# A change to a kernel

A Trainium2 kernel in Tile. Each change is traced through the code before it is run; then its result is given, and at the end why.

## The reference

~~~python
import numpy as np
import jax
import jax.numpy as jnp
def _softmax(x, axis=-1):
    return jax.nn.softmax(x, axis=axis)
def _gelu(x):
    return jax.nn.gelu(x, approximate=True)
def _silu(x):
    return jax.nn.silu(x)
def _sigmoid(x):
    return jax.nn.sigmoid(x)
def _layernorm(x, axis=-1, eps=1e-05):
    m = jnp.mean(x, axis=axis, keepdims=True)
    v = jnp.var(x, axis=axis, keepdims=True)
    return (x - m) / jnp.sqrt(v + eps)
def _scatter_add(tgt, idx, src, axis=0):
    return tgt.at[idx].add(src)
def _segment_sum(src, seg, n):
    return jax.ops.segment_sum(src, seg, n)
kernel_name = 'mk_recurrent_d1_jaxref_r8_0623eb'
def setup_inputs(seed: int=0):
    np.random.seed(seed)
    _w = jnp.asarray
    def _L0_attn_setup():
        import jax, jax.numpy as jnp
        import numpy as np
        B, S, H = (8, 128, 128)
        HEADS = 8
        HD = H // HEADS
        LAMBDA_INIT = 0.8
        LN_EPS = 1e-05
        key = jax.random.key(seed)
        ks = jax.random.split(key, 16)
        xavier = float(np.sqrt(6.0 / (H + H)))
        inp = {'hidden_states': jax.random.normal(ks[0], (B, S, H), dtype=jnp.float32), 'Wq': jax.random.uniform(ks[1], (H, H), jnp.float32, -xavier, xavier), 'bq': jnp.zeros((H,), jnp.float32), 'Wk': jax.random.uniform(ks[2], (H, H), jnp.float32, -xavier, xavier), 'bk': jnp.zeros((H,), jnp.float32), 'Wv': jax.random.uniform(ks[3], (H, H), jnp.float32, -xavier, xavier), 'bv': jnp.zeros((H,), jnp.float32), 'Wo': jax.random.uniform(ks[4], (H, H), jnp.float32, -xavier, xavier), 'bo': jnp.zeros((H,), jnp.float32), 'lambda_q1': 0.02 * jax.random.normal(ks[5], (HD,), jnp.float32), 'lambda_k1': 0.02 * jax.random.normal(ks[6], (HD,), jnp.float32), 'lambda_q2': 0.02 * jax.random.normal(ks[7], (HD,), jnp.float32), 'lambda_k2': 0.02 * jax.random.normal(ks[8], (HD,), jnp.float32), 'ln_w': jnp.ones((H,), jnp.float32), 'ln_b': jnp.zeros((H,), jnp.float32)}
        return inp
    _L0_attn_in = _L0_attn_setup()
    def _L0_ffn_setup():
        import jax, jax.numpy as jnp
        import numpy as np
        HIDDEN = 128
        NUM_EXPERTS = 8
        TOP_K = 2
        B, S = (2, 256)
        key = jax.random.key(seed)
        k1, k2, k3, k4, k5 = jax.random.split(key, 5)
        d, dff, E = (HIDDEN, 4 * HIDDEN, NUM_EXPERTS)
        x = jax.random.normal(k1, (B, S, d), dtype=jnp.float32)
        W1 = jax.random.normal(k2, (E, d, dff), dtype=jnp.float32) * (1.0 / np.sqrt(d))
        b1 = jax.random.normal(k3, (E, dff), dtype=jnp.float32) * 0.01
        W2 = jax.random.normal(k4, (E, dff, d), dtype=jnp.float32) * (1.0 / np.sqrt(dff))
        b2 = jax.random.normal(k5, (E, d), dtype=jnp.float32) * 0.01
        return {'x': x, 'W1': W1, 'b1': b1, 'W2': W2, 'b2': b2}
    _L0_ffn_in = _L0_ffn_setup()
    _d = {'L0_attn_hidden_states': _L0_attn_in['hidden_states'], 'L0_attn_Wq': _L0_attn_in['Wq'], 'L0_attn_bq': _L0_attn_in['bq'], 'L0_attn_Wk': _L0_attn_in['Wk'], 'L0_attn_bk': _L0_attn_in['bk'], 'L0_attn_Wv': _L0_attn_in['Wv'], 'L0_attn_bv': _L0_attn_in['bv'], 'L0_attn_Wo': _L0_attn_in['Wo'], 'L0_attn_bo': _L0_attn_in['bo'], 'L0_attn_lambda_q1': _L0_attn_in['lambda_q1'], 'L0_attn_lambda_k1': _L0_attn_in['lambda_k1'], 'L0_attn_lambda_q2': _L0_attn_in['lambda_q2'], 'L0_attn_lambda_k2': _L0_attn_in['lambda_k2'], 'L0_attn_ln_w': _L0_attn_in['ln_w'], 'L0_attn_ln_b': _L0_attn_in['ln_b'], 'L0_ffn_W1': _L0_ffn_in['W1'], 'L0_ffn_b1': _L0_ffn_in['b1'], 'L0_ffn_W2': _L0_ffn_in['W2'], 'L0_ffn_b2': _L0_ffn_in['b2']}
    _x0 = _d['L0_attn_hidden_states']
    _d['L0_attn_hidden_states'] = jax.random.normal(jax.random.fold_in(jax.random.key(seed), 1), (8, 512, 128), dtype=_x0.dtype)
    del _x0
    return _d
def reference(L0_attn_hidden_states, L0_attn_Wq, L0_attn_bq, L0_attn_Wk, L0_attn_bk, L0_attn_Wv, L0_attn_bv, L0_attn_Wo, L0_attn_bo, L0_attn_lambda_q1, L0_attn_lambda_k1, L0_attn_lambda_q2, L0_attn_lambda_k2, L0_attn_ln_w, L0_attn_ln_b, L0_ffn_W1, L0_ffn_b1, L0_ffn_W2, L0_ffn_b2):
    def _L0_attn_ref(hidden_states, Wq, bq, Wk, bk, Wv, bv, Wo, bo, lambda_q1, lambda_k1, lambda_q2, lambda_k2, ln_w, ln_b):
        import jax, jax.numpy as jnp
        import numpy as np
        B, S, H = (8, 128, 128)
        HEADS = 8
        HD = H // HEADS
        LAMBDA_INIT = 0.8
        LN_EPS = 1e-05
        b, s, h = hidden_states.shape
        q = hidden_states @ Wq + bq
        k = hidden_states @ Wk + bk
        v = hidden_states @ Wv + bv
        q = q.reshape(b, s, HEADS, HD).transpose(0, 2, 1, 3)
        k = k.reshape(b, s, HEADS, HD).transpose(0, 2, 1, 3)
        v = v.reshape(b, s, HEADS, HD).transpose(0, 2, 1, 3)
        scores = jnp.einsum('bhqd,bhkd->bhqk', q, k) / jnp.sqrt(jnp.float32(HD))
        attn = jax.nn.softmax(scores, axis=-1)
        half = HEADS // 2
        v1 = jnp.concatenate([v[:, :half], v[:, :half]], axis=1)
        v2 = jnp.concatenate([v[:, half:], v[:, half:]], axis=1)
        out1 = jnp.einsum('bhqk,bhkd->bhqd', attn, v1)
        out2 = jnp.einsum('bhqk,bhkd->bhqd', attn, v2)
        lam1 = jnp.exp(jnp.sum(lambda_q1 * lambda_k1))
        lam2 = jnp.exp(jnp.sum(lambda_q2 * lambda_k2))
        lam = lam1 - lam2 + LAMBDA_INIT
        attn_out = out1 - lam * out2
        attn_out = attn_out.transpose(0, 2, 1, 3).reshape(b, s, h)
        mu = jnp.mean(attn_out, axis=-1, keepdims=True)
        var = jnp.var(attn_out, axis=-1, keepdims=True)
        normed = (attn_out - mu) / jnp.sqrt(var + LN_EPS) * ln_w + ln_b
        attn_out = (1.0 - LAMBDA_INIT) * normed
        return attn_out @ Wo + bo
    def _L0_ffn_ref(x, W1, b1, W2, b2):
        import jax, jax.numpy as jnp
        import numpy as np
        HIDDEN = 128
        NUM_EXPERTS = 8
        TOP_K = 2
        B, S = (2, 256)
        Bm, Sm, d = x.shape
        E = W1.shape[0]
        x_flat = x.reshape(-1, d)
        h = jnp.mod(x_flat[:, :TOP_K].sum(axis=1).astype(jnp.int32), E)
        sel = jnp.stack([h, jnp.mod(h + 1, E)], axis=1)
        def step(acc, params):
            e, W1e, b1e, W2e, b2e = params
            w = jnp.any(sel == e, axis=1).astype(x.dtype) / TOP_K
            y = jnp.maximum(x_flat @ W1e + b1e, 0.0) @ W2e + b2e
            return (acc + w[:, None] * y, None)
        init = jnp.zeros_like(x_flat)
        out_flat, _ = jax.lax.scan(step, init, (jnp.arange(E), W1, b1, W2, b2))
        return out_flat.reshape(Bm, Sm, d)
    x = L0_attn_hidden_states
    xn = _layernorm(x, axis=-1)
    s = _L0_attn_ref(xn, L0_attn_Wq, L0_attn_bq, L0_attn_Wk, L0_attn_bk, L0_attn_Wv, L0_attn_bv, L0_attn_Wo, L0_attn_bo, L0_attn_lambda_q1, L0_attn_lambda_k1, L0_attn_lambda_q2, L0_attn_lambda_k2, L0_attn_ln_w, L0_attn_ln_b)
    g = _silu(_L0_ffn_ref(xn, L0_ffn_W1, L0_ffn_b1, L0_ffn_W2, L0_ffn_b2))
    x = x + s * g
    return x
_drawn_inputs = setup_inputs
def setup_inputs(seed=0):
    import zlib
    import numpy as np
    out = dict(_drawn_inputs(seed))
    spreads = {'L0_attn_bq': (0.0, 0.8),
     'L0_attn_bk': (0.0, 2.0),
     'L0_attn_bv': (0.0, 0.1),
     'L0_attn_bo': (0.0, 0.301),
     'L0_attn_ln_w': (1.0, 0.6),
     'L0_attn_ln_b': (0.0, 0.8)}
    factors = {'L0_attn_lambda_q1': 64.0,
     'L0_attn_lambda_k1': 45.911,
     'L0_attn_lambda_q2': 64.0,
     'L0_attn_lambda_k2': 64.0,
     'L0_ffn_b1': 42.798,
     'L0_ffn_b2': 31.351}
    for name, (base, spread) in spreads.items():
        noise = np.random.default_rng([zlib.crc32(name.encode()), seed]).standard_normal(out[name].shape)
        drawn = base * np.exp(spread * noise) if base else spread * noise
        out[name] = jnp.asarray(drawn.astype(out[name].dtype))
    for name, factor in factors.items():
        out[name] = (out[name] * factor).astype(out[name].dtype)
    return out
~~~

## The kernel

This version passes the check below. Parts that the changes do not touch are left out, as marked.

~~~python
# ... lines 1 to 5 stand in the diff
from concourse.masks import make_identity
from concourse._compat import with_exitstack
F32 = mybir.dt.float32
F16 = mybir.dt.float16
BF = mybir.dt.bfloat16
I32 = mybir.dt.int32
AF = mybir.ActivationFunctionType
ALU = mybir.AluOpType
AX = mybir.AxisListType
PSUM = bass.MemoryType.PSUM
P = 128
NB = 8
S = 512
D = 128
NH = 8
HD = 16
NJ = 4
NT = NB * NJ
E = 8
FF = 512
NFC = FF // P
EPS = 1e-5
LAMBDA_INIT = 0.8
NU = (NT * P + E * (P - 1)) // P
NUP = 40
# ... lines 31 to 40 stand in the diff
    tc: tile.TileContext,
    x, Wq, bq, Wk, bk, Wv, bv, Wo, bo, lq1, lk1, lq2, lk2, ln_w, ln_b,
# ... lines 43 to 50 stand in the diff
    scr_y = nc.dram_tensor("scr_y", [NU * P, D], F32, kind="Internal").ap()
    scr_e = nc.dram_tensor("scr_e", [E + 1, P, REC], F32, kind="Internal").ap()
    cst = ctx.enter_context(tc.tile_pool(name="cst", bufs=1))
    res = ctx.enter_context(tc.tile_pool(name="res", bufs=1))
    wk2 = ctx.enter_context(tc.tile_pool(name="wk2", bufs=2))
    wk3 = ctx.enter_context(tc.tile_pool(name="wk3", bufs=3))
    epool = ctx.enter_context(tc.tile_pool(name="epool", bufs=8))
    wpool = ctx.enter_context(tc.tile_pool(name="wpool", bufs=3))
    p_sc = ctx.enter_context(tc.tile_pool(name="p_sc", bufs=2, space=PSUM))
    p_mx = ctx.enter_context(tc.tile_pool(name="p_mx", bufs=2, space=PSUM))
    p_av = ctx.enter_context(tc.tile_pool(name="p_av", bufs=1, space=PSUM))
    p_h = ctx.enter_context(tc.tile_pool(name="p_h", bufs=1, space=PSUM))
    p_m = ctx.enter_context(tc.tile_pool(name="p_m", bufs=2, space=PSUM))
    def mtile(name, shape=None, dt=F32):
        return p_m.tile(shape or [P, 512], dt, tag="m", name=name)
    def const(name, shape, dt=F32):
# ... lines 67 to 101 stand in the diff
    nc.vector.tensor_copy(ident16, ident)
    iota_i = const("iota_i", [P, P], I32)
    nc.gpsimd.iota(iota_i, pattern=[[1, P]], base=0, channel_multiplier=0)
    iota_f = const("iota_f", [P, P])
    nc.vector.tensor_copy(iota_f, iota_i)
    iota_b = const("iota_b", [P, P], BF)
    nc.vector.tensor_copy(iota_b, iota_i)
    pid_i = const("pid_i", [P, 1], I32)
    nc.gpsimd.iota(pid_i, pattern=[[0, 1]], base=0, channel_multiplier=1)
    pid_f = const("pid_f", [P, 1])
    nc.vector.tensor_copy(pid_f, pid_i)
    upper = const("upper", [P, P], BF)
    nc.vector.tensor_scalar(upper, iota_f, pid_f, None, op0=ALU.is_gt)
    ones16 = const("ones16", [P, P], BF)
    nc.vector.memset(ones16, 1.0)
    mhalf = const("mhalf", [P, NT])
    nc.gpsimd.memset(mhalf, -0.5)
    wqp = const("wqp", [P, HD, NH])
    wkp = const("wkp", [P, HD, NH])
    nc.vector.tensor_scalar(
        wqp, wq_sb.rearrange("p (h d) -> p d h", d=HD), 0.25, None, op0=ALU.mult
    )
    nc.vector.tensor_copy(wkp, wk_sb.rearrange("p (h d) -> p d h", d=HD))
    wqp = wqp.rearrange("p d h -> p (d h)")
    wkp = wkp.rearrange("p d h -> p (d h)")
    identp = const("identp", [P, HD, NH])
    nc.vector.tensor_copy(identp, ident.rearrange("p (h d) -> p d h", d=HD))
    pb = mtile("ps_b")
    nc.tensor.matmul(
        pb[:, :2], lhsT=identp.rearrange("p d h -> p (d h)"), rhs=qkb, start=True, stop=True
    )
    qkbp = const("qkbp", [P, 2])
    nc.vector.tensor_scalar(qkbp[:, 0:1], pb[:, 0:1], 0.25, None, op0=ALU.mult)
    nc.vector.tensor_copy(qkbp[:, 1:2], pb[:, 1:2])
    lprod = const("lprod", [P, 2, HD])
    for i in range(2):
        nc.vector.tensor_mul(lprod[:, i, :], lam_in[:, 2 * i, :], lam_in[:, 2 * i + 1, :])
    lsum = const("lsum", [P, 2])
    nc.vector.tensor_reduce(lsum, lprod, AX.X, ALU.add)
    lexp = const("lexp", [P, 2])
    nc.scalar.activation(lexp, lsum, AF.Exp)
    nlam = const("nlam", [P, 1])
    nc.vector.tensor_sub(nlam, lexp[:, 1:2], lexp[:, 0:1])
    nc.vector.tensor_scalar(nlam, nlam, LAMBDA_INIT, None, op0=ALU.subtract)
    wvm = const("wvm", [P, D // 2])
    nc.vector.scalar_tensor_tensor(
        wvm, wv_sb[:, D // 2:], nlam, wv_sb[:, :D // 2], op0=ALU.mult, op1=ALU.add
    )
    bvm = const("bvm", [P, D // 2])
    nc.vector.scalar_tensor_tensor(
        bvm, bv_bc[:, D // 2:], nlam, bv_bc[:, :D // 2], op0=ALU.mult, op1=ALU.add
    )
    NST = 3
    qst = [const(f"qst{i}", [P, NH, S], BF) for i in range(NST)]
    kst = [const(f"kst{i}", [P, NH, S], BF) for i in range(NST)]
    vag = [const(f"vag{i}", [P, NJ, 4, 32]) for i in range(NB)]
# ... lines 158 to 172 stand in the diff
            nc.vector.bn_stats(st[:, j, :], src[:, j, :])
        for j in range(NJ):
# ... lines 175 to 194 stand in the diff
        nc.sync.dma_start(
            scr_x[b * NJ * P:(b + 1) * NJ * P].rearrange("(j p) d -> p j d", p=P),
# ... lines 197 to 203 stand in the diff
        xT = wk2.tile([P, S], F32, tag="xT", name=f"xT{b}")
        nc.scalar.copy(xT, tr)
        yield
        for w, bi, scr in ((wqp, 0, scr_q), (wkp, 1, scr_k)):
            ps = mtile(f"ps_qk{b}_{bi}")
# ... lines 209 to 233 stand in the diff
            nc.tensor.matmul(
                pv[:, j * 64:(j + 1) * 64], lhsT=xT[:, j * P:(j + 1) * P], rhs=wvm,
                start=True, stop=True,
            )
        nc.vector.tensor_tensor(
            vag[b][:, :, :, 0:HD],
            pv[:, :NJ * 64].rearrange("p (j h d) -> p j h d", j=NJ, d=HD),
            bvm.rearrange("p (h d) -> p h d", d=HD).unsqueeze(1).to_broadcast([P, NJ, 4, HD]),
            op=ALU.add,
# ... lines 243 to 254 stand in the diff
        mx = wk2.tile([P, 4 * NJ], F32, tag="mx", name=f"mx{gm}")
        for h in range(4 * g, 4 * g + 4):
            for j in range(NJ):
                ps = p_mx.tile([P, S], F32, tag="mx", name=f"ps_mx{b}_{h}_{j}")
                nc.tensor.matmul(
                    ps, lhsT=qs[0:96, h, j * P:(j + 1) * P], rhs=ks[0:96, h, :],
                    start=True, stop=True,
                )
                i = (h % 4) * NJ + j
                nc.vector.tensor_reduce(mx[:, i:i + 1], ps, AX.X, ALU.max)
                if h % 4 == 3 and j == NJ - 1:
                    break
                yield
        nm = wk2.tile([P, 2, 4 * NJ], BF, tag="nmx", name=f"nmx{gm}")
        nc.vector.tensor_scalar(nm[:, 0, :], mx, -1.0, None, op0=ALU.mult)
        nc.vector.scalar_tensor_tensor(
            nm[:, 1, :], mx, -1.0, nm[:, 0, :], op0=ALU.mult, op1=ALU.subtract
        )
        tp = mtile(f"ps_nm{gm}", [P, P], BF)
        nc.tensor.transpose(tp[0:32, :], nm.rearrange("p r c -> p (r c)"), ident16)
        nt = wk2.tile([32, P], BF, tag="nt", name=f"nt{gm}")
        nc.vector.tensor_copy(nt, tp[0:32, :])
        nc.sync.dma_start(scr_m[gm].rearrange("r c p -> (r c) p"), nt)
        nc.sync.dma_start(
            qs[96:98, 4 * g:4 * g + 4, :].rearrange("p h s -> p (h s)"),
            scr_m[gm].rearrange("r c p -> r (c p)"),
        )
        yield
    aS = {}
    def attention(gm):
        b, g = gm // 2, gm % 2
        qs, ks, va = qst[b % NST], kst[b % NST], vag[b]
        if True:
            av = p_av.tile([P, S], F32, tag="av", name=f"ps_av{b}_{g}")
            for c in range(NJ):
                es = []
                for jh in range(4):
                    h = 4 * g + jh
                    ps = p_sc.tile([P, S], F32, tag="sc", name=f"ps_sc{b}_{h}_{c}")
                    nc.tensor.matmul(
                        ps, lhsT=ks[0:98, h, c * P:(c + 1) * P], rhs=qs[0:98, h, :],
                        start=True, stop=True,
                    )
                    e = epool.tile([P, S], F32, tag="e", name=f"e{b}_{h}_{c}")
                    nc.scalar.activation(e, ps, AF.Exp)
                    es.append(e)
                    yield
# ... lines 302 to 306 left out
            avs = wk2.tile([P, S], F32, tag="avs", name=f"avs{b}_{g}")
            nc.scalar.copy(avs, av)
            fill.append(attn_out(b, g, avs))
    def attn_out(b, g, avs):
        tr = mtile(f"ps_a{b}_{g}")
        for j in range(NJ):
            nc.tensor.transpose(tr[:, j * P:(j + 1) * P], avs[:, j * P:(j + 1) * P], ident)
        tv = tr.rearrange("p (j h c) -> p j h c", j=NJ, c=32)
        rd = wk2.tile([P, NJ, 4], F32, tag="rd", name=f"rd{b}_{g}")
        nc.vector.reciprocal(rd, tv[:, :, :, HD])
        if g == 0:
            aS[b] = wk2.tile([P, NJ, D], F32, tag="aS", name=f"aS{b}")
        a = aS[b]
        nc.vector.tensor_tensor(
            a[:, :, g * 64:(g + 1) * 64].rearrange("p j (h d) -> p j h d", d=HD),
            tv[:, :, :, 0:HD], rd.unsqueeze(3).to_broadcast([P, NJ, 4, HD]), op=ALU.mult,
        )
        yield
# ... lines 325 to 331 stand in the diff
            nc.tensor.transpose(tr[:, j * P:(j + 1) * P], an[:, j, :], ident)
        aT = wk2.tile([P, S], F32, tag="aT", name=f"aT{b}")
        nc.scalar.copy(aT, tr)
        yield
        po = mtile(f"ps_o{b}")
        for j in range(NJ):
            nc.tensor.matmul(
                po[:, j * P:(j + 1) * P], lhsT=aT[:, j * P:(j + 1) * P], rhs=wop,
                start=True, stop=True,
            )
        s_sb = wk2.tile([P, NJ, D], F32, tag="an", name=f"s{b}")
        nc.vector.tensor_tensor(
            s_sb, po.rearrange("p (j d) -> p j d", d=D),
            bop.unsqueeze(1).to_broadcast([P, NJ, D]), op=ALU.add,
        )
        nc.sync.dma_start(scr_s[b], s_sb)
        yield
    osc = 0.5 * (1.0 - LAMBDA_INIT)
    wop = const("wop", [P, D])
    bop = const("bop", [P, D])
    def out_proj_setup():
        nc.vector.tensor_scalar(
            wop, wo_sb, lnwb[:, 0:1], osc, op0=ALU.mult, op1=ALU.mult
        )
        lb = const("lb", [P, P])
        nc.vector.tensor_scalar(
            lb, lnwb[:, 1:2].to_broadcast([P, P]), osc, None, op0=ALU.mult
        )
        ps = mtile("ps_bo")
        nc.tensor.matmul(ps[:, :D], lhsT=lb, rhs=wo_sb, start=True, stop=True)
# ... lines 362 to 413 stand in the diff
                nc.sync.dma_start(scr_e[E], rec)
# ... lines 415 to 421 stand in the diff
        tf = const("ff" + tag, [P, n])
        nc.vector.tensor_copy(tf, ti)
        gt = const("fg" + tag, [P, n])
        nc.vector.tensor_tensor(gt, tf, src, op=ALU.is_gt)
        nc.vector.tensor_sub(tf, tf, gt)
        return tf
    def routing():
        sg = const("sg", [P, NT])
        nc.vector.tensor_scalar(sg, s01, 0.0, None, op0=ALU.is_ge)
        nc.vector.tensor_scalar(sg, sg, 2.0, -1.0, op0=ALU.mult, op1=ALU.add)
        ab = const("ab", [P, NT])
        nc.vector.tensor_mul(ab, s01, sg)
        fl = floor_nonneg(ab, NT, "s")
        nc.vector.tensor_mul(fl, fl, sg)
        nc.vector.tensor_scalar(fl, fl, 32.0, None, op0=ALU.add)
        h8 = const("h8", [P, NT])
        nc.vector.tensor_scalar(h8, fl, 0.125, None, op0=ALU.mult)
        f8 = floor_nonneg(h8, NT, "h")
        hm = const("hm", [P, NT])
        nc.vector.scalar_tensor_tensor(hm, f8, -8.0, fl, op0=ALU.mult, op1=ALU.add)
        oh = const("oh", [P, E, NT])
        oh16 = const("oh16", [P, E, NT], BF)
        for g in range(E):
            nc.vector.tensor_scalar(oh[:, g, :], hm, float(g), None, op0=ALU.is_equal)
        nc.vector.tensor_copy(oh16, oh)
        yield
        rank = mtile("ps_rank")
        tot = mtile("ps_tot")
        ohf = oh16.rearrange("p g t -> p (g t)")
        nc.tensor.matmul(rank[:, :E * NT], lhsT=upper, rhs=ohf, start=True, stop=True)
        nc.tensor.matmul(tot[:, :E * NT], lhsT=ones16, rhs=ohf, start=True, stop=True)
        tots = const("tots", [P, E, NT])
        nc.vector.tensor_copy(tots.rearrange("p g t -> p (g t)"), tot[:, :E * NT])
        keep = const("keep", [P, E, NT])
        nc.vector.memset(keep, 1.0)
        nc.vector.memset(keep[:, :, 0:1], 0.0)
        cum = const("cum", [P, E, NT])
        nc.vector.tensor_tensor_scan(
            cum.rearrange("p g t -> p (g t)"), keep.rearrange("p g t -> p (g t)"),
            tots.rearrange("p g t -> p (g t)"), 0.0, op0=ALU.mult, op1=ALU.add,
        )
        tl = const("tl", [P, E])
        nc.vector.tensor_scalar(
            tl, cum[:, :, NT - 1], float(P - 1), 1.0 / P, op0=ALU.add, op1=ALU.mult
        )
        nt = floor_nonneg(tl, E, "t")
        end = const("end", [P, E])
        nc.vector.tensor_tensor_scan(
            end, keep[:, 0, 1:2].to_broadcast([P, E]), nt, 0.0, op0=ALU.mult, op1=ALU.add
        )
        beg = const("beg", [P, E])
        nc.vector.tensor_sub(beg, end, nt)
        nc.vector.tensor_scalar(beg, beg, float(P), None, op0=ALU.mult)
        at = const("at", [P, E, NT])
        nc.vector.tensor_sub(at, cum, tots)
        nc.vector.tensor_tensor(
            at, at, rank[:, :E * NT].rearrange("p (g t) -> p g t", t=NT), op=ALU.add
        )
        nc.vector.tensor_tensor(
            at, at, beg.unsqueeze(2).to_broadcast([P, E, NT]), op=ALU.add
        )
        nc.vector.tensor_mul(at, at, oh)
        pos = const("pos", [P, NT])
        nc.vector.tensor_reduce(pos, at.rearrange("p g t -> p t g"), AX.X, ALU.add)
        nc.vector.tensor_copy(pos_i, pos)
        pu = const("pu", [P, NT])
        nc.vector.tensor_scalar(pu, pos, 1.0 / P, None, op0=ALU.mult)
        pu = floor_nonneg(pu, NT, "u")
        pr = const("pr", [P, NT])
        nc.vector.scalar_tensor_tensor(
            pr, pu, -float(P), pos, op0=ALU.mult, op1=ALU.add
        )
        ge = const("ge", [P, NUP, E])
        nc.vector.tensor_tensor(
            ge, iota_f[:, :NUP].unsqueeze(2).to_broadcast([P, NUP, E]),
            end.unsqueeze(1).to_broadcast([P, NUP, E]), op=ALU.is_ge,
        )
# ... lines 499 to 505 stand in the diff
        nc.vector.tensor_tensor(
            beq, iota_b[:, :NUP].unsqueeze(1).to_broadcast([P, NT, NUP]),
            pu.unsqueeze(2).to_broadcast([P, NT, NUP]), op=ALU.is_equal,
        )
        bb = wk2.tile([P, NT, 2, NUP], BF, tag="pl2", name="bb", bufs=1)
        nc.vector.tensor_tensor(
            bb[:, :, 0, :], beq, iota_b[:, :NT].unsqueeze(2).to_broadcast([P, NT, NUP]),
            op=ALU.mult,
        )
        nc.vector.tensor_scalar(bb[:, :, 1, :], beq, pid_f, None, op0=ALU.mult)
        yield
        for t in range(NT):
            A = wk3.tile([P, P], BF, tag="A", name=f"A{t}")
            nc.vector.tensor_scalar(A, iota_b, pr[:, t:t + 1], None, op0=ALU.is_equal)
            nc.tensor.matmul(
                ps[:, :2 * NUP], lhsT=A, rhs=bb[:, t].rearrange("p r u -> p (r u)"),
                start=(t == 0), stop=(t == NT - 1),
            )
            if t % 8 == 7:
                yield
        iv = const("iv", [P, 2, NUP])
        nc.vector.tensor_copy(iv.rearrange("p r u -> p (r u)"), ps[:, :2 * NUP])
        ivf = const("ivf", [P, NUP])
        nc.vector.scalar_tensor_tensor(
            ivf, iv[:, 0, :], float(P), iv[:, 1, :], op0=ALU.mult, op1=ALU.add
        )
        nc.vector.tensor_copy(inv_i, ivf)
        yield
    slots = {}
    def slot_load(u):
        xg = wk3.tile([P, D], F32, tag="xg", name=f"xg{u}", bufs=4)
        nc.gpsimd.indirect_dma_start(
# ... lines 538 to 548 stand in the diff
            slot_load(0)
            slot_load(1)
        if u + 2 < NU:
            slot_load(u + 2)
        xg, w = slots.pop(u)
        tr = mtile(f"ps_x{u}")
        nc.tensor.transpose(tr[:, :P], xg, ident)
        xf = wk2.tile([P, P], F32, tag="xf", name=f"xf{u}")
        nc.scalar.activation(xf, tr[:, :P], AF.Copy, scale=XS)
        xh = wk2.tile([P, 2, P], F16, tag="xh", name=f"xh{u}")
        nc.gpsimd.tensor_scalar(xh[:, 0, :], xf, 1.0, 0.0, op0=ALU.mult, op1=ALU.add)
# ... lines 560 to 566 stand in the diff
                for n, (wi, xi) in enumerate(((0, 0), (0, 1), (1, 0))):
                    nc.tensor.matmul(
                        ph[:, c * P:(c + 1) * P],
                        lhsT=w1[:, e, wi * FF + c * P:wi * FF + (c + 1) * P],
                        rhs=xh[:, xi, :], start=(n == 0), stop=(n == 2),
                    )
                if c == 1:
# ... lines 574 to 595 stand in the diff
                    start=(e == 0 and c == 0), stop=(e == 1 and c == NFC - 1),
                )
                if c == 1:
                    yield
# ... lines 600 to 607 stand in the diff
        f = wk2.tile([P, NJ, D], F32, tag="f", name=f"f{b}")
        for j in range(NJ):
            t = b * NJ + j
            nc.gpsimd.indirect_dma_start(
# ... lines 612 to 618 stand in the diff
        th = wk2.tile([P, NJ, D], F32, tag="th", name=f"th{b}")
        nc.scalar.activation(th, f, AF.Tanh, scale=0.5)
        nc.vector.scalar_tensor_tensor(th, th, 1.0, f, op0=ALU.add, op1=ALU.mult)
        yield
        nc.gpsimd.tensor_tensor(th, th, sb, op=ALU.mult)
        nc.vector.tensor_tensor(xs, th, xs, op=ALU.add)
        nc.sync.dma_start(out[b].rearrange("(p j) d -> p j d", j=NJ), xs)
        yield
    fill = deque()
    back = deque()
    def take(q):
        while q:
            try:
                next(q[0])
                return True
            except StopIteration:
                q.popleft()
        return False
# ... lines 637 to 680 stand in the diff
        'L0_attn_ln_b', 'L0_ffn_W1', 'L0_ffn_b1', 'L0_ffn_W2', 'L0_ffn_b2']
_OUTS = [((8, 512, 128), 'float32')]
def kernel(**inputs):
    import numpy as _np
    import concourse.bacc as _bacc
    import concourse.tile as _tile
    from concourse import mybir as _mybir
    from concourse.bass_utils import run_bass_kernel_spmd as _run
    nc = _bacc.Bacc("TRN2", target_bir_lowering=False, num_devices=1)
    arrays, args = {}, []
    for name in _INS:
        a = _np.ascontiguousarray(inputs[name])
        if a.dtype.kind in "iu":
            a = a.astype(_np.int64)
        arrays[f"in_{name}_dram"] = a
        args.append(nc.dram_tensor(f"in_{name}_dram", a.shape, _mybir.dt.from_np(a.dtype), kind="ExternalInput").ap())
    for i, (shape, dtype) in enumerate(_OUTS):
        dt = _mybir.dt.from_np(_np.dtype(dtype))
        args.append(nc.dram_tensor(f"out_{i}_dram", shape, dt, kind="ExternalOutput").ap())
# ... lines 700 to 704 left out
~~~

## The check

Each version is built for the chip and then run in the instruction-level simulator with its race detector on. The run must end, and the outputs must be finite and agree with the reference within bounds. A version can fail by a data race, a semaphore race, a deadlock, NaN or inf, wrong values, a read of memory that it has not written, or a refusal by the build. The simulator fills memory that was never written with NaN and refuses most reads of bytes that still belong to an earlier tile. Tile gives a tile its slot at its first write; tiles of one tag take their slots in the order in which the code first writes them, while other ready work may be reordered; a deadlock over slots is found when the kernel is built. The race detector takes semaphore waits and drains, with what follows from them, as order. Queue order serves between TensorE's matmuls and transposes, except in the row-tile case below; on another engine it does not order a compute instruction's write after an earlier compute instruction's read, whatever the distance. It also counts as data races, when nothing orders them, two engines on one PSUM bank and 32-partition quadrant, reads included; two matmuls from different row tiles of one tiling mode into one bank and quadrant; and two Pool instructions in which different Q7 cores both read or both write the same 16 partitions, the cores being counted from each operand's start partition. A wait on an engine's compute instruction covers its earlier compute instructions. Most reads of SBUF or PSUM bytes last written under another tensor's name are refused, padding included.

## Change 1, to the kernel above

~~~diff
--- before.py
+++ after.py
@@ -1,5 +1,5 @@
 from collections import deque
-from contextlib import ExitStack
+from contextlib import ExitStack, nullcontext
 import concourse.bass as bass
 import concourse.tile as tile
 from concourse import bass_utils, mybir
@@ -31,10 +31,9 @@
 XS = 256.0
 WS = 256.0
 HS = XS * WS
-RW2 = FF
-RB1 = RW2 + FF
-RCC = RB1 + 2 * NFC
-REC = RCC + D
+RB1 = FF
+RB2 = RB1 + NFC
+REC = RB2 + D
 @with_exitstack
 def kernel_body(
     ctx: ExitStack,
@@ -43,8 +42,8 @@
     W1, b1, W2, b2, out,
 ):
     nc = tc.nc
-    scr_q = nc.dram_tensor("scr_q", [NB, 6, P, S], BF, kind="Internal").ap()
-    scr_k = nc.dram_tensor("scr_k", [NB, 6, P, S], BF, kind="Internal").ap()
+    scr_q = nc.dram_tensor("scr_q", [NB, 3, P, S], BF, kind="Internal").ap()
+    scr_k = nc.dram_tensor("scr_k", [NB, 3, P, S], BF, kind="Internal").ap()
     scr_m = nc.dram_tensor("scr_m", [2 * NB, 2, 4 * NJ, P], BF, kind="Internal").ap()
     scr_s = nc.dram_tensor("scr_s", [NB, P, NJ, D], F32, kind="Internal").ap()
     scr_x = nc.dram_tensor("scr_x", [NT * P, D], F32, kind="Internal").ap()
@@ -67,35 +66,37 @@
         return cst.tile(shape, dt, tag=name, name=name)
     xt = {}
     def load_x(b):
-        xt[b] = wk3.tile([P, NJ, D], F32, tag="xin", name=f"xin{b}", bufs=4)
+        if b % 2 == 0:
+            xt["t"] = wpool.tile([P, 2, NJ, D], F32, tag="w", name=f"xin{b}", bufs=4)
+        xt[b] = xt["t"][:, b % 2]
         nc.sync.dma_start(xt[b], x[b].rearrange("(p j) d -> p j d", j=NJ))
     load_x(0)
     wq_sb = const("wq_sb", [P, D])
     wk_sb = const("wk_sb", [P, D])
     wv_sb = const("wv_sb", [P, D])
     wo_sb = const("wo_sb", [P, D])
+    qkb = const("qkb", [P, 2])
+    bv_bc = const("bv_bc", [P, D])
+    lam_in = const("lam_in", [P, 4, HD])
+    lnwb = const("lnwb", [P, 2])
+    bo_bc = const("bo_bc", [P, D])
+    b1row = const("b1row", [E * NFC, P])
     nc.scalar.dma_start(wq_sb, Wq)
     nc.scalar.dma_start(wk_sb, Wk)
-    qkb = const("qkb", [P, 2])
-    nc.scalar.dma_start(qkb[:, 0:1], bq.rearrange("(p o) -> p o", o=1))
+    nc.sync.dma_start(qkb[:, 0:1], bq.rearrange("(p o) -> p o", o=1))
     nc.scalar.dma_start(qkb[:, 1:2], bk.rearrange("(p o) -> p o", o=1))
-    lam_in = const("lam_in", [P, 4, HD])
+    for b in range(1, NB):
+        load_x(b)
+    nc.scalar.dma_start(wv_sb, Wv)
     for i, l in enumerate((lq1, lk1, lq2, lk2)):
         nc.scalar.dma_start(lam_in[:, i, :], l.partition_broadcast(P))
-    nc.scalar.dma_start(wv_sb, Wv)
-    bv_bc = const("bv_bc", [P, D])
     nc.scalar.dma_start(bv_bc, bv.partition_broadcast(P))
-    load_x(1)
-    nc.sync.dma_start(wo_sb, Wo)
-    lnwb = const("lnwb", [P, 2])
-    nc.sync.dma_start(lnwb[:, 0:1], ln_w.rearrange("(p o) -> p o", o=1))
-    nc.sync.dma_start(lnwb[:, 1:2], ln_b.rearrange("(p o) -> p o", o=1))
-    bo_bc = const("bo_bc", [P, D])
-    nc.sync.dma_start(bo_bc, bo.partition_broadcast(P))
-    for b in range(2, 4):
-        load_x(b)
-    b1row = const("b1row", [E * NFC, P])
     nc.sync.dma_start(b1row, b1.rearrange("e (c p) -> (e c) p", p=P))
+    def late_loads():
+        nc.sync.dma_start(wo_sb, Wo)
+        nc.sync.dma_start(lnwb[:, 0:1], ln_w.rearrange("(p o) -> p o", o=1))
+        nc.sync.dma_start(lnwb[:, 1:2], ln_b.rearrange("(p o) -> p o", o=1))
+        nc.sync.dma_start(bo_bc, bo.partition_broadcast(P))
     ident = const("ident", [P, P])
     make_identity(nc, ident)
     ident16 = const("ident16", [P, P], BF)
@@ -158,15 +159,14 @@
     def fixed(b):
         nc.gpsimd.memset(vag[b][:, :, :, 17:32], 0.0)
         nc.gpsimd.memset(vag[b][:, :, :, 16:17], 1.0)
-    for t in kst:
-        nc.vector.memset(t[96:98], 1.0)
+    nc.gpsimd.memset(kst[0][96:98], 1.0)
     def rstd_of(mv, n, tag):
         ve = wk3.tile([P, n], F32, tag="ve" + tag, name="ve" + tag)
         nc.vector.tensor_scalar(ve, mv[:, :, 1], EPS, None, op0=ALU.add)
         r = wk3.tile([P, n], F32, tag="rs" + tag, name="rs" + tag)
         nc.gpsimd.tensor_tensor(r, ve, mhalf[:, :n], op=ALU.pow)
         return r
-    def norm_tiles(src, dst, tag, first):
+    def norm_tiles(src, dst, tag, eng=None, act=False):
         st = wk3.tile([P, NJ, 6], F32, tag="st" + tag, name="st" + tag)
         mv = wk3.tile([P, NJ, 2], F32, tag="mv" + tag, name="mv" + tag)
         for j in range(NJ):
@@ -175,20 +175,28 @@
             nc.vector.bn_aggr(mv[:, j, :], st[:, j, :])
         r = rstd_of(mv, NJ, tag)
         nm = wk3.tile([P, NJ], F32, tag="nm" + tag, name="nm" + tag)
-        nc.vector.tensor_scalar(nm, mv[:, :, 0], -1.0, None, op0=ALU.mult)
-        for j in range(NJ):
-            eng = nc.vector if first else nc.gpsimd
-            eng.tensor_scalar(
-                dst[:, j, :], src[:, j, :], nm[:, j:j + 1], r[:, j:j + 1],
-                op0=ALU.add, op1=ALU.mult,
-            )
+        if act:
+            nc.vector.scalar_tensor_tensor(
+                nm, mv[:, :, 0], -1.0, r, op0=ALU.mult, op1=ALU.mult
+            )
+        else:
+            nc.vector.tensor_scalar(nm, mv[:, :, 0], -1.0, None, op0=ALU.mult)
+        for j in range(NJ):
+            if act:
+                nc.scalar.activation(
+                    dst[:, j, :], src[:, j, :], AF.Identity,
+                    bias=nm[:, j:j + 1], scale=r[:, j:j + 1],
+                )
+            else:
+                eng.tensor_scalar(
+                    dst[:, j, :], src[:, j, :], nm[:, j:j + 1], r[:, j:j + 1],
+                    op0=ALU.add, op1=ALU.mult,
+                )
     s01 = const("s01", [P, NT])
     def layer_norm(b):
-        if b + 3 < NB and b > 0:
-            load_x(b + 3)
         xs = xt.pop(b)
         xn = epool.tile([P, NJ, D], F32, tag="e", name=f"xn{b}")
-        norm_tiles(xs, xn, "x", b == 0)
+        norm_tiles(xs, xn, "x", eng=nc.vector if b == 0 else None, act=b > 0)
         nc.vector.tensor_tensor(
             s01[:, b * NJ:(b + 1) * NJ], xn[:, :, 0], xn[:, :, 1], op=ALU.add
         )
@@ -197,7 +205,12 @@
             xn,
         )
         return xn
-    def prep(b, xn):
+    def prep(b, xn=None):
+        if xn is None:
+            xn = wk2.tile([P, NJ, D], F32, tag="xp", name=f"xp{b}")
+            nc.sync.dma_start(
+                xn, scr_x[b * NJ * P:(b + 1) * NJ * P].rearrange("(j p) d -> p j d", p=P)
+            )
         tr = mtile(f"ps_t{b}")
         for j in range(NJ):
             nc.tensor.transpose(tr[:, j * P:(j + 1) * P], xn[:, j, :], ident)
@@ -209,25 +222,21 @@
             nc.tensor.matmul(ps, lhsT=w, rhs=xT, start=True, stop=True)
             pl = wk2.tile([P, 3, S], BF, tag="pl", name=f"pl{b}_{bi}")
             r1 = wk2.tile([P, S], F32, tag="r1", name=f"r1{b}_{bi}")
-            nc.scalar.activation(pl[:, 0, :], ps, AF.Identity, bias=qkbp[:, bi:bi + 1])
+            h0 = 2 * bi
+            nc.scalar.activation(pl[:, h0, :], ps, AF.Identity, bias=qkbp[:, bi:bi + 1])
             nc.vector.scalar_tensor_tensor(
-                r1, ps, qkbp[:, bi:bi + 1], pl[:, 0, :], op0=ALU.add, op1=ALU.subtract
-            )
-            nc.gpsimd.tensor_scalar(
-                pl[:, 1, :], r1, 1.0, 0.0, op0=ALU.mult, op1=ALU.add
-            )
-            nc.gpsimd.tensor_tensor(pl[:, 2, :], r1, pl[:, 1, :], op=ALU.subtract)
-            yield
-            pick = (0, 0, 0, 1, 1, 2) if bi == 0 else (0, 1, 2, 0, 1, 0)
-            sv = scr[b].rearrange("t p s -> p t s")
-            if bi == 0:
-                nc.sync.dma_start(sv[:, 0:3, :], pl[:, 0:1, :].to_broadcast([P, 3, S]))
-                nc.sync.dma_start(sv[:, 3:5, :], pl[:, 1:2, :].to_broadcast([P, 2, S]))
-                nc.sync.dma_start(sv[:, 5:6, :], pl[:, 2:3, :])
+                r1, ps, qkbp[:, bi:bi + 1], pl[:, h0, :], op0=ALU.add, op1=ALU.subtract
+            )
+            pi = (0, 1, 2) if bi == 0 else (2, 1, 0)
+            if b == 0:
+                nc.vector.tensor_copy(pl[:, 1, :], r1)
+                nc.vector.tensor_tensor(pl[:, pi[2], :], r1, pl[:, 1, :], op=ALU.subtract)
             else:
-                nc.sync.dma_start(sv[:, 0:3, :], pl)
-                nc.sync.dma_start(sv[:, 3:5, :], pl[:, 0:2, :])
-                nc.sync.dma_start(sv[:, 5:6, :], pl[:, 0:1, :])
+                nc.gpsimd.tensor_scalar(
+                    pl[:, 1, :], r1, 1.0, 0.0, op0=ALU.mult, op1=ALU.add
+                )
+                nc.gpsimd.tensor_tensor(pl[:, pi[2], :], r1, pl[:, 1, :], op=ALU.subtract)
+            nc.sync.dma_start(scr[b].rearrange("t p s -> p t s"), pl)
             yield
         pv = mtile(f"ps_v{b}")
         for j in range(NJ):
@@ -243,12 +252,14 @@
         )
         fixed(b)
         yield
-    def load_stacks(b):
-        for dst, scr in ((qst, scr_q), (kst, scr_k)):
-            nc.sync.dma_start(
-                dst[b % NST][0:96].rearrange("p h s -> p (h s)"),
-                scr[b].rearrange("t (d h) s -> (t d) (h s)", h=NH),
-            )
+    def load_stacks(b, h0=0, h1=NH):
+        for dst, scr, lows in ((qst, scr_q, (0, 0, 0)), (kst, scr_k, (0, 1, 2))):
+            sv = scr[b].rearrange("t (d h) s -> (t d) h s", h=NH)
+            for row, n, lo in ((0, 48, lows[0]), (48, 32, lows[1]), (80, 16, lows[2])):
+                nc.sync.dma_start(
+                    dst[b % NST][row:row + n, h0:h1, :],
+                    sv[16 * lo:16 * lo + n, h0:h1, :],
+                )
     def rowmax(gm):
         b, g = gm // 2, gm % 2
         qs, ks = qst[b % NST], kst[b % NST]
@@ -325,7 +336,7 @@
         if g == 0:
             return
         an = wk2.tile([P, NJ, D], F32, tag="an", name=f"an{b}")
-        norm_tiles(a, an, "a", False)
+        norm_tiles(a, an, "a", eng=nc.gpsimd)
         yield
         tr = mtile(f"ps_at{b}")
         for j in range(NJ):
@@ -362,52 +373,32 @@
         nc.vector.scalar_tensor_tensor(
             bop, bo_bc, 0.5, ps[:, :D], op0=ALU.mult, op1=ALU.add
         )
-    nb1 = const("nb1", [P, E, NFC])
     def expert_setup():
+        b1s = const("b1s", [P, E, NFC])
         ps = mtile("ps_b1")
         nc.tensor.transpose(ps[:, :E * NFC], b1row, ident[:E * NFC, :E * NFC])
         nc.vector.tensor_scalar(
-            nb1.rearrange("p e c -> p (e c)"), ps[:, :E * NFC], -HS, None, op0=ALU.mult
-        )
-        yield
+            b1s.rearrange("p e c -> p (e c)"), ps[:, :E * NFC], HS, None, op0=ALU.mult
+        )
         for e in range(E):
             w1 = wk2.tile([P, FF], F32, tag="f", name=f"w1in{e}")
-            w2 = wk2.tile([P, NFC, D], F32, tag="th", name=f"w2in{e}")
             b2e = wk2.tile([P, 2, D], F32, tag="b2e", name=f"b2e{e}")
             nc.sync.dma_start(w1, W1[e])
-            nc.sync.dma_start(w2, W2[e].rearrange("(c p) d -> p c d", p=P))
             nc.sync.dma_start(b2e[:, 0, :], b2[e].partition_broadcast(P))
             nc.sync.dma_start(b2e[:, 1, :], b2[(e + 1) % E].partition_broadcast(P))
-            rec = wpool.tile([P, REC], F32, tag="w", name=f"rec{e}")
-            hl = rec[:, :RW2].bitcast(F16)
+            rec = wk2.tile([P, REC], F32, tag="rec", name=f"rec{e}")
+            hl = rec[:, :RB1].bitcast(F16)
             hi, lo = hl[:, 0:FF], hl[:, FF:2 * FF]
-            w2s = rec[:, RW2:RB1]
             nc.scalar.activation(hi, w1, AF.Copy, scale=WS)
             nc.vector.scalar_tensor_tensor(
                 lo, w1, WS, hi, op0=ALU.mult, op1=ALU.subtract
             )
+            nc.vector.tensor_copy(rec[:, RB1:RB2], b1s[:, e, :])
+            nc.gpsimd.tensor_tensor(
+                b2e[:, 0, :], b2e[:, 0, :], b2e[:, 1, :], op=ALU.add
+            )
             nc.gpsimd.tensor_scalar(
-                w2s, w2.rearrange("p c d -> p (c d)"), 0.5 / HS, 0.0,
-                op0=ALU.mult, op1=ALU.add,
-            )
-            nc.vector.tensor_copy(rec[:, RB1:RB1 + NFC], nb1[:, e, :])
-            nc.vector.tensor_scalar(
-                rec[:, RB1 + NFC:RCC], nb1[:, e, :], -1.0, None, op0=ALU.mult
-            )
-            nb = wk2.tile([P, NFC, P], F32, tag="aS", name=f"nb{e}")
-            nc.scalar.copy(nb, nb1[:, e, :].unsqueeze(2).to_broadcast([P, NFC, P]))
-            ps = mtile(f"ps_c{e}")
-            for c in range(NFC):
-                nc.tensor.matmul(
-                    ps[:, :D], lhsT=nb[:, c, :],
-                    rhs=w2s[:, c * D:(c + 1) * D],
-                    start=(c == 0), stop=(c == NFC - 1),
-                )
-            nc.vector.tensor_tensor(
-                b2e[:, 0, :], b2e[:, 0, :], b2e[:, 1, :], op=ALU.add
-            )
-            nc.vector.scalar_tensor_tensor(
-                rec[:, RCC:], b2e[:, 0, :], 0.5, ps[:, :D], op0=ALU.mult, op1=ALU.subtract
+                rec[:, RB2:], b2e[:, 0, :], 0.5, 0.0, op0=ALU.mult, op1=ALU.add
             )
             nc.sync.dma_start(scr_e[e], rec)
             if e == 0:
@@ -415,7 +406,7 @@
             yield
     inv_i = const("inv_i", [P, NUP], I32)
     pos_i = const("pos_i", [P, NT], I32)
-    grp_i = const("grp_i", [P, NUP], I32)
+    grp_i = const("grp_i", [P, 2, NUP], I32)
     def floor_nonneg(src, n, tag):
         ti = const("fi" + tag, [P, n], I32)
         nc.vector.tensor_copy(ti, src)
@@ -499,7 +490,13 @@
         gs = const("gs", [P, NUP])
         nc.vector.tensor_reduce(gs, ge, AX.X, ALU.add)
         nc.vector.tensor_scalar(gs, gs, float(E - 1), None, op0=ALU.min)
-        nc.vector.tensor_copy(grp_i, gs)
+        nc.vector.tensor_copy(grp_i[:, 0, :], gs)
+        g2 = const("g2", [P, NUP])
+        nc.vector.tensor_scalar(
+            g2, gs, float(E - 1), -float(E), op0=ALU.is_equal, op1=ALU.mult
+        )
+        nc.vector.scalar_tensor_tensor(g2, gs, 1.0, g2, op0=ALU.add, op1=ALU.add)
+        nc.vector.tensor_copy(grp_i[:, 1, :], g2)
         yield
         ps = mtile("ps_inv")
         beq = wk2.tile([P, NT, NUP], BF, tag="r1", name="beq")
@@ -538,11 +535,19 @@
             out=xg, out_offset=None, in_=scr_x,
             in_offset=bass.IndirectOffsetOnAxis(ap=inv_i[:, u:u + 1], axis=0),
         )
-        w = wpool.tile([P, 2, REC], F32, tag="w", name=f"w{u}")
-        r = nc.sync.value_load(grp_i[0:1, u:u + 1], min_val=0, max_val=E - 1)
-        nc.sync.dma_start(
-            w, scr_e[bass.ds(r, 2)].rearrange("e p f -> p e f")
-        )
+        w = wpool.tile([P, 2, REC + FF], F32, tag="w", name=f"w{u}", bufs=4)
+        with tc.issue_after(slots["dma"]) if "dma" in slots else nullcontext():
+            r = nc.sync.value_load(grp_i[0:1, 0, u:u + 1], min_val=0, max_val=E - 1)
+            r2 = nc.sync.value_load(grp_i[0:1, 1, u:u + 1], min_val=0, max_val=E - 1)
+            nc.sync.dma_start(
+                w[:, :, :REC], scr_e[bass.ds(r, 2)].rearrange("e p f -> p e f")
+            )
+            for e, ri in enumerate((r, r2)):
+                dma = nc.sync.dma_start(
+                    w[:, e, REC:].rearrange("p (o c d) -> p o c d", o=1, d=D),
+                    W2[bass.ds(ri, 1)].rearrange("e (c p) d -> p e c d", p=P),
+                )
+        slots["dma"] = dma.ins
         slots[u] = (xg, w)
     def slot(u):
         if u == 0:
@@ -560,7 +565,7 @@
         nc.gpsimd.tensor_tensor(xh[:, 1, :], xf, xh[:, 0, :], op=ALU.subtract)
         yield
         hid = []
-        w1 = w[:, :, :RW2].bitcast(F16)
+        w1 = w[:, :, :RB1].bitcast(F16)
         for e in range(2):
             ph = p_h.tile([P, FF], F32, tag="h", name=f"ps_h{u}_{e}")
             for c in range(NFC):
@@ -574,22 +579,22 @@
                     yield
             hd = wk2.tile([P, NFC, P], F32, tag="hd", name=f"hd{u}_{e}", bufs=3)
             if e == 0:
-                nbs = w[:, 0, RB1:RB1 + NFC]
-                nc.vector.tensor_tensor(
-                    hd, ph.rearrange("p (c t) -> p c t", t=P),
-                    nbs.unsqueeze(2).to_broadcast([P, NFC, P]), op=ALU.max,
-                )
+                for c in range(NFC):
+                    nc.vector.tensor_scalar(
+                        hd[:, c, :], ph[:, c * P:(c + 1) * P],
+                        w[:, 0, RB1 + c:RB1 + c + 1], 0.0, op0=ALU.add, op1=ALU.max,
+                    )
             else:
                 for c in range(NFC):
                     nc.scalar.activation(
                         hd[:, c, :], ph[:, c * P:(c + 1) * P], AF.Relu,
-                        bias=w[:, 1, RB1 + NFC + c:RB1 + NFC + c + 1],
+                        bias=w[:, 1, RB1 + c:RB1 + c + 1],
                     )
             hid.append(hd)
             yield
         py = mtile(f"ps_y{u}")
         for e in range(2):
-            w2s = w[:, e, RW2:RB1]
+            w2s = w[:, e, REC:]
             for c in range(NFC):
                 nc.tensor.matmul(
                     py[:, :D], lhsT=hid[e][:, c, :], rhs=w2s[:, c * D:(c + 1) * D],
@@ -600,8 +605,8 @@
             if e == 0:
                 yield
         ys = wk3.tile([P, D], F32, tag="ys", name=f"ys{u}")
-        nc.scalar.copy(ys, py[:, :D])
-        nc.gpsimd.tensor_tensor(ys, ys, w[:, 0, RCC:], op=ALU.add)
+        nc.scalar.activation(ys, py[:, :D], AF.Copy, scale=0.5 / HS)
+        nc.gpsimd.tensor_tensor(ys, ys, w[:, 0, RB2:REC], op=ALU.add)
         nc.sync.dma_start(scr_y[u * P:(u + 1) * P], ys)
         yield
     def finish(b):
@@ -612,7 +617,7 @@
                 out=f[:, j, :], out_offset=None, in_=scr_y,
                 in_offset=bass.IndirectOffsetOnAxis(ap=pos_i[:, t:t + 1], axis=0),
             )
-        xs = wk3.tile([P, NJ, D], F32, tag="xin", name=f"xo{b}", bufs=4)
+        xs = wk2.tile([P, NJ, D], F32, tag="xp", name=f"xo{b}")
         nc.sync.dma_start(xs, x[b].rearrange("(p j) d -> p j d", j=NJ))
         sb = wk2.tile([P, NJ, D], F32, tag="aS", name=f"sb{b}")
         nc.sync.dma_start(sb, scr_s[b])
@@ -637,44 +642,52 @@
     def drain(gen):
         for _ in gen:
             pass
-    drain(prep(0, layer_norm(0)))
-    load_stacks(0)
-    xns = {b: layer_norm(b) for b in range(1, NB)}
+    xns = {0: layer_norm(0)}
+    drain(prep(0, xns[0]))
+    load_stacks(0, 0, 4)
+    load_stacks(0, 4, 8)
+    for b in range(1, NB):
+        xns[b] = layer_norm(b)
     drain(rowmax(0))
-    for b in range(1, NB):
-        drain(prep(b, xns[b]))
-        if b < 2:
-            load_stacks(b)
+    drain(routing())
+    drain(expert_setup())
+    drain(prep(1, xns[1]))
+    load_stacks(1)
+    for i in (1, 2):
+        nc.gpsimd.memset(kst[i][96:98], 1.0)
+    drain(rowmax(1))
+    late_loads()
     out_proj_setup()
-    drain(routing())
-    drain(rowmax(1))
-    drain(expert_setup())
     for u in range(NU):
         back.append(slot(u))
     per = 16
+    last = 4
     total = 2 * NB * per
     n_back = NU * 9
     done = 0
     for gm in range(2 * NB):
         if gm % 2 == 0 and gm // 2 + 2 < NB:
+            drain(prep(gm // 2 + 2))
             load_stacks(gm // 2 + 2)
+        if gm == 2 * NB - last + 1:
+            while take(back):
+                pass
+            for b in range(gm // 2):
+                fill.append(finish(b))
         mxg = rowmax(gm + 2) if gm + 2 < 2 * NB else iter(())
         step = 0
         for _ in attention(gm):
             next(mxg, None)
             take(fill)
             step += 1
-            want = (gm * per + step) * n_back // (total - 32)
+            want = (gm * per + step) * n_back // (total - last * per)
             while done < want and take(back):
                 done += 1
         drain(mxg)
-    while take(back):
-        pass
+        if gm % 2 and gm > 2 * NB - last:
+            fill.append(finish(gm // 2))
     while take(fill):
         pass
-    fin = [finish(b) for b in range(NB)]
-    for f in fin:
-        drain(f)
 _INS = ['L0_attn_hidden_states', 'L0_attn_Wq', 'L0_attn_bq', 'L0_attn_Wk', 'L0_attn_bk',
         'L0_attn_Wv', 'L0_attn_bv', 'L0_attn_Wo', 'L0_attn_bo', 'L0_attn_lambda_q1',
         'L0_attn_lambda_k1', 'L0_attn_lambda_q2', 'L0_attn_lambda_k2', 'L0_attn_ln_w',
~~~

### Trace

1. Hunks in order.
 - Imports and constants: `RB1`=512, `RB2`=516, `REC`=644.
 - `scr_q`, `scr_k`: 3 planes each.
 - `load_x`: pairs of blocks in one tile of tag "w", bufs=4.
 - Const loads: moved, four of them into `late_loads`.
 - `kst` ones: from Vector to Pool, `kst[0]` early, the other two later.
 - `norm_tiles`: ScalarE path for blocks 1 to 7.
 - `prep`: may reload `xn` from `scr_x` (tag "xp"); new plane order.
 - `load_stacks`: three DMAs per stack.
 - `expert_setup`: bias HS·b1, no correction matmul, record in wk2 tag "rec".
 - `grp_i` [P,2,NUP], `g2`.
 - `slot_load`: W2 straight from the input, `issue_after`.
 - `slot`: Vector add and max, final scale 0.5/HS.
 - `finish` and the driver: new order.

2. Does the plane order keep the six products? q planes are hi, mid, lo. For k, `h0`=2 and `pi[2]`=0, so scratch planes are lo, mid, hi. q rows read planes 0,1,2 | 0,1 | 0. k rows start at 0, 16 and 32: lo,mid,hi | mid,hi | hi. The pairs are hi·lo, mid·mid, lo·hi, hi·mid, mid·hi, hi·hi, the old six. Each plane has 16 d rows, and t and d merge since 16·8·512 equals P·S. Rows 0 to 95 are covered; all three `pl` planes are written for both `bi`.

3. Does the norm on ScalarE agree? `nm` = −mean·r, then r·x+nm, equal to (x−mean)·r. Both operands are [P,1] fp32.

4. Expert algebra: `ph` holds HS·xW1. Adding HS·b1 and taking relu gives HS·h. After W2, the scale 0.5/HS gives 0.5·y, and the record adds 0.5(b2[e]+b2[e+1]). A group 7 slot reads records 7 and 8, where 8 is a copy of record 0. `g2` for 7: 7+1−8 = 0; for 0: 1; for 6: 7. W2 indices stay in 0..7. The formula closes.

5. Are all bytes of `w` written under its name? The first DMA writes columns 0..643 of both experts; the W2 DMAs write 644..1155 of each. `rec`: 1024 fp16 fill 512 words, then 4 and 128. Full. The W2 view is [128,1,4,128] on both sides.

6. Slots of "w": xin0, xin2, xin4, xin6 take four; their last readers are layer norms traced before slot 0. Later w tiles reuse them. `slot_load(u+2)` holds at most three live. `issue_after` points only to an earlier SP DMA, so it adds no backward edge.

7. Space, in bytes per partition:
 - stacks 49152, `vag` 16384, epool 16384, wpool 4·9248=36992;
 - consts about 21312;
 - wk2 double tags 2·25040=50080, `hd` 6144, `bb` 5120;
 - wk3 about 5696.
 The sum is 207264 against about 212,800, so about 5,500 remain. PSUM banks stay 2+2+1+1+2=8.

8. Driver: at gm=12 the target is (192+step)·351//192, so the slots are exhausted by then. At gm=13 `back` is emptied and finish(0..5) queued behind attn_out(6,0). Is `scr_s[5]` traced earlier? attn_out(5,1) was queued after gm=11 and the queue is FIFO, so yes. finish(6) follows attn_out(6,1), finish(7) follows attn_out(7,1). Tag "aS" has aS6 open while sb0..sb5 pass: the second slot serves them in turn, and even if sb1 waited for aS6, attn_out(6,1) needs no later aS tile. Tag "xp": xp7 is traced at gm=10, before xo0.

9. Late loads are traced before `out_proj_setup`, their first reader. `wv_sb`, `lam_in` and `bv_bc` are loaded before `wvm` and `bvm`. `routing` reads `s01` after all eight layer norms. prep(2) to prep(7) read `scr_x` after its writes and with the same "(j p)" layout. qst[0] for block 3 is filled at gm=2, after attention(1).

10. The ones rows: `nc.gpsimd.memset(kst[0][96:98], 1.0)` and `for i in (1, 2): nc.gpsimd.memset(kst[i][96:98], 1.0)`. The values arrive before attention reads rows 96 and 97, and the DMAs write rows 0..95 only. What are the Pool neighbours? The operand starts at partition 96, so by the check's counting core 0 writes the group 96..111. `fixed(1)` issues `nc.gpsimd.memset(vag[b][:, :, :, 16:17], 1.0)`, starting at partition 0, so core 6 writes that same group.

11. Does a wait stand between them? The two memsets share no tile. Pool's kst[1] memset needs no result of `vag[1]`, and `rowmax(1)` between them puts nothing on Pool. DMA completions into kst[1] rows 0..95 say nothing about the vag memset. The Trainium skill warns that consecutive Pool instructions are no barrier between Q7 cores, and asks for a wait on the producer's completion semaphore before a Pool instruction that reads partitions a different core wrote. Reordering only swaps in another full-partition Pool write, such as `r` or `xh`, as the neighbour.

12. The early one: `kst[0][96:98]` stands behind the `mhalf` memset and ahead of the `pow` writing `r`. `pow` needs Vector's `ve` and the earlier `mhalf`; neither wait covers the later kst memset. Core 0 and core 6 again both write 96..111 with no printed order. The old `nc.vector.memset` had no such partner. The bytes differ, but the check's rule names partitions rather than bytes. Whether the builder adds a wait for this shape does not show in the printed lines.

13. Weighing: algebra, indices, slots, space and driver order all close. The one open place is the Pool memsets starting at partition 96 beside full-partition Pool writes, met first at the kst[0] memset. Read as written, the check counts that as a data race. If the builder orders such pairs, or only shared bytes count, the version should pass. The forecast is a data race, with considerable doubt.

Verdict before the run: it fails with a data race (chance of passing: 45 in 100).

### Result

The version passed the check.

## Why change 1 passed

A near version produced NaN or inf:

~~~text
NonfiniteError: scr_s has 65536 nan elements, 100%
~~~

From that version to this one:

~~~diff
--- before.py
+++ after.py
@@ -673,5 +673,5 @@
             while take(back):
                 pass
-            for b in range(NB - 1):
+            for b in range(gm // 2):
                 fill.append(finish(b))
         mxg = rowmax(gm + 2) if gm + 2 < 2 * NB else iter(())
@@ -685,7 +685,8 @@
                 done += 1
         drain(mxg)
+        if gm % 2 and gm > 2 * NB - last:
+            fill.append(finish(gm // 2))
     while take(fill):
         pass
-    drain(finish(NB - 1))
 _INS = ['L0_attn_hidden_states', 'L0_attn_Wq', 'L0_attn_bq', 'L0_attn_Wk', 'L0_attn_bk',
         'L0_attn_Wv', 'L0_attn_bv', 'L0_attn_Wo', 'L0_attn_bo', 'L0_attn_lambda_q1',
~~~

The easiest break is the order in which `finish` and `attn_out` enter `fill`. `finish(b)` reads `scr_s[b]`, which `attn_out(b, 1, ...)` writes with `nc.sync.dma_start(scr_s[b], s_sb)`. Tile derives the dependency from the traced order, so the write must be traced first.

At gm=13 `back` is emptied, then `for b in range(gm // 2)` queues finish(0) to finish(5). `attn_out(5, 1)` entered the FIFO after gm=11, so all six reads follow their writes. `attn_out(6, 1)` enters only at the end of attention(13). Then `if gm % 2 and gm > 2 * NB - last` queues finish(6), and at gm=15 finish(7) in the same way.

The near version used `range(NB - 1)`, so finish(6) was queued at gm=13, ahead of `attn_out(6, 1)`. Its read of `scr_s[6]` was traced before any write. One block holds 128·4·128 = 65536 elements, exactly the "65536 nan elements, 100%" of the message. The message does not name the block, but the differing lines single out 6.

The deciding rule comes from the code and the message: a read traced before its only writer finds unwritten scratch. The `scr_y` reads are safe because all slots are traced before any finish.

The trace in hindsight. Step 8 had the real risk right: it placed finish(6) after `attn_out(6, 1)` and finish(7) after `attn_out(7, 1)`. The forecast failed in steps 10 to 13, on `nc.gpsimd.memset(kst[0][96:98], 1.0)` and its two later counterparts.

The core count from start partition 96 is sound, and the hazard of two cores on one group is real on trn2. What was assumed is the missing order: step 11 went from "share no tile" to no wait between the instructions, and step 12 listed only the waits that the data of `pow` needs. Step 12 then admitted that the builder's waits do not show, yet step 13 let the suspicion decide. Step 11 also misplaced `rowmax(1)`: the driver calls it after the memsets of `kst[1]` and `kst[2]`, so only the DMAs of `load_stacks(1)` are traced between the `vag[1]` memsets and the kst[1] memset. Step 7 left one 2048-byte tag out of wk2: its double-buffered tags come to about 54,200 bytes, so the sum is about 211,400 and about 1,400 bytes remain, which still fits.

The run reports no race. Which wait orders these pairs, or why the detector does not count them, does not follow from the printed lines, and the pass does not settle it for a chip. The suspected memsets are in the passing version. The printed code supported a pass on everything else, and the open question should have stayed a minor risk.

To carry over. When a driver's consumers are moved into a FIFO shared with their producers, list for each block when the producer is appended and when the consumer is, above all for the block still in progress at the switch. An order that the printed lines merely fail to show is a doubt, not a found race.
